# A change to a kernel

A Trainium2 kernel in raw Bass. Each change is traced through the code before it is run; then its result is given, and at the end why.

## The inputs

The reference program's inputs, by name, type and shape:

~~~text
x: float32 [64, 64, 256]
ctx_1024: float32 [64, 64, 128]
fside_BxSx2_0: float32 [64, 64, 2]
L0_attn_Wq: float32 [256, 256]
L0_attn_bq: float32 [256]
L0_attn_Wk: float32 [256, 256]
L0_attn_bk: float32 [256]
L0_attn_Wv: float32 [256, 256]
L0_attn_bv: float32 [256]
L0_attn_Wo: float32 [256, 256]
L0_attn_bo: float32 [256]
L0_xattn_Wq: float32 [256, 256]
L0_xattn_Wkv: float32 [128, 512]
L0_xattn_Wout: float32 [256, 256]
L0_xattn_bout: float32 [256]
L0_ffn_w_gate: float32 [1024, 256]
L0_ffn_w_up: float32 [1024, 256]
L0_ffn_w_down: float32 [256, 1024]
~~~

## The kernel

This version passes the check below. Parts that the changes do not touch are left out, as marked.

~~~python
from contextlib import ExitStack
import concourse.bass as bass
from concourse import mybir
F32 = mybir.dt.float32
F32R = mybir.dt.float32r
F16 = mybir.dt.float16
BF16 = mybir.dt.bfloat16
ALU = mybir.AluOpType
ACT = mybir.ActivationFunctionType
AX_X = mybir.AxisListType.X
P = 128
SEQ = 64
NSEQ = 64
E = 256
CTX = 128
HID = 1024
TOK = 256
NT = NSEQ * SEQ // TOK
BPT = TOK // SEQ
NG = 8
EC = E // P
VW = 64
LN_EPS = 1e-5
M_CLAMP = 60000.0
# ... lines 25 to 30 left out
class Tile:
    def __init__(self, turn, parity):
        self.turn, self.parity = turn, parity
        self.n = turn * 2 + parity
    def back(self, k):
        m = self.parity - k
        return Tile(self.turn + m // 2 if m >= 0 else self.turn - (-m + 1) // 2, m % 2)
def there(t, tiles=NT):
    return not isinstance(t.n, int) or 0 <= t.n < tiles
def nth(t, per_tile, k):
    return t.n * per_tile + k
def dmas(t, count):
# ... lines 43 to 56 stand in the diff
    return nc.tensor.matmul(out, w_lo, x_hi, start=False, stop=last)
def split_weights(nc, parts):
    with nc.semaphore("w_loaded") as loaded, nc.semaphore("w_scaled") as scaled, \
            nc.semaphore("w_hi_done") as hi_done, nc.semaphore("w_lo_done") as lo_done, nc.Block() as block:
        @block.sync
        def _(sp):
            for dram, raw, _, _, _ in parts:
                sp.dma_start(raw, dram).then_inc(loaded, 16)
# ... lines 65 to 74 left out
def rotary_tables(nc, pos_dram, cols_dram, cs_dram):
    n = NSEQ * SEQ
    with ExitStack() as ctx:
# ... lines 78 to 98 left out
        def _(dve):
# ... lines 100 to 115 left out
            nc.vector.tensor_scalar(pos[:], pos[:], cols[:, 1:2], None, ALU.mult).then_inc(step, 1)
# ... lines 117 to 121 left out
def attention(nc, heads, d_head, rope, src, kv_src, w_dram, x_out, consts):
    G = heads // NG
    SPLIT = 3 * d_head * G
    CONST = 0 if rope else SELF_CONST
    ROWS_M = SPLIT + CONST
# ... lines 127 to 133 stand in the diff
        def sb(name, shape, dt):
            return ctx.enter_context(nc.sbuf_tensor(f"{pre}_{name}", shape, dt))
        def ps(name, shape):
            return ctx.enter_context(nc.psum_tensor(f"{pre}_{name}", shape, F32))
        def sem(name):
            return ctx.enter_context(nc.semaphore(f"{pre}_{name}"))
        wq = [sb(f"wq{i}", [P, EC, E], F32R) for i in range(2)]
        wk = [sb(f"wk{i}", [P, KC, E], F32R) for i in range(2)]
        wv = [sb(f"wv{i}", [P, KC, E], F32R) for i in range(2)]
        wo = [sb(f"wo{i}", [P, EC, E], F32R) for i in range(2)]
# ... lines 144 to 149 left out
        qin = None if rope else [sb(f"qin{i}", [P, EC, TOK], F32) for i in range(2)]
        kvin = [sb(f"kvin{i}", [P, KC, TOK], F32) for i in range(2)] if rope else None
        tok_in = [sb(f"tok{i}", [P, 2, E], F32) for i in range(2)]
        tok_a = [sb(f"toka{i}", [P, 2, E], F32) for i in range(2)] if rope else None
        kv_hi = [sb(f"kv_hi{i}", [P, KC, TOK], F32R) for i in range(2)]
        kv_lo = [sb(f"kv_lo{i}", [P, KC, TOK], F32R) for i in range(2)]
        q_hi = [sb("q_hi", [P, EC, TOK], F32R)] if rope else kv_hi
        q_lo = [sb("q_lo", [P, EC, TOK], F32R)] if rope else kv_lo
        qk16 = sb("qk16", [P, 2, 2, EC, TOK], F16)
        if rope:
            cs = [sb(f"cs{i}", [P, 2, TOK], F32) for i in range(2)]
            rot = sb("rot", [P, 2, 3, EC, TOK], F32)
# ... lines 162 to 165 left out
        Vb = [sb(f"Vb{i}", [P, 2, heads, VW], F32) for i in range(2)]
        PT = [sb(f"PT{i}", [P, heads * SEQ], F32) for i in range(2)]
        mx = sb("mx", [P, MCOL], F32)
        mT = sb("mT", [MCOL, P], F16)
        rec = sb("rec", [P, 2, heads // 2, 2], F32)
        On = sb("On", [P, 2, 2, E // 2], F32)
        aT_hi, aT_lo = sb("aT_hi", [P, 2, 2, P], F32R), sb("aT_lo", [P, 2, 2, P], F32R)
        y = sb("y", [P, 2, E], F32)
        stats = sb("stats", [P, 2, 6], F32)
        mv = sb("mv", [P, 2, 2], F32)
        rstd = sb("rstd", [P, 2], F32)
        x_new = [sb(f"xn{i}", [P, 2, E], F32) for i in range(2)]
        bo_bc = sb("bo", [P, E], F32)
        minus_half = sb("mh", [P, 1], F32)
        ident = sb("ident", [P, P], F32)
        if not rope:
# ... lines 182 to 185 left out
            bv_bc = sb("bv", [P, E], F32)
            bqk = sb("bqk", [P, 2, EC], F32)
        psX = [ps(f"psX{i}", [P, 512]) for i in range(2)]
        psM = [ps(f"psM{i}", [P, 512]) for i in range(2)]
        psJ = [ps(f"psJ{i}", [P, 512]) for i in range(2)]
# ... lines 191 to 196 stand in the diff
        s_mask = sem("masks_cast")
        s_split = sem("inputs_split")
        s_qkproj = sem("qk_projected")
        s_hi = sem("qk_high")
        s_lo = sem("qk_low")
        s_vproj = sem("v_projected")
        s_vb = sem("v_placed")
        s_scr = [sem(f"{n}_parts_stored") for n in "qk"]
        s_qr = sem("q_rows_loaded")
        s_k3 = [sem(f"k_rows_loaded{i}") for i in range(2)]
        s_q3 = sem("q_spread")
        s_mscore = sem("max_scores")
        s_mx = sem("maxima")
        s_mtr = sem("maxima_transposed")
        s_mt = sem("maxima_copied")
        s_mrow = [sem(f"shift_rows{i}") for i in range(2)]
        s_xscore = sem("scores")
        s_exp = sem("probs")
        s_pv = sem("pv_done")
        s_rec = sem("sums_inverted")
        s_on = sem("normalised")
        s_atr = sem("attn_transposed")
        s_ahi = sem("attn_high")
        s_alo = sem("attn_low")
        s_proj = sem("out_projected")
        s_xb = sem("residual_biased")
        s_y = sem("residual_added")
        s_stat = sem("stats_done")
        s_var = sem("variance_done")
        s_eps = sem("eps_added")
        s_rstd = sem("rstd_done")
        s_new = sem("normed")
        s_store = [sem(f"out_stored{i}") for i in range(2)]
        if rope:
            s_xtr = sem("input_transposed")
            s_xhi = sem("input_high")
            s_xlo = sem("input_low")
            s_plain = sem("rot_plain")
            s_swap = sem("rot_swapped")
            s_cos = sem("rot_by_cos")
# ... lines 237 to 243 stand in the diff
        const_loads = [(bo_bc[:], consts["bo"]), (ident[:], consts["ident"]), (head_rows[:], consts["head_rows"])]
        if not rope:
            const_loads += [(mask_raw[:, 0], consts["mask_q"]), (mask_raw[:, 1], consts["mask_k"]), (bv_bc[:], consts["bv"]), (bqk[:], consts["bqk"])]
        for i in range(2):
            const_loads += [(K3[i][SPLIT:ROWS_X, :, :], consts["k_rows"])]
            if not rope:
                const_loads += [(Q3[i][SPLIT:ROWS_M], consts["q_rows"])]
# ... lines 251 to 309 stand in the diff
        def _(pool):
            nc.gpsimd.memset(minus_half[:], -0.5).then_inc(s_init, 1)
            for i in range(2):
                nc.gpsimd.memset(Vb[i][:], 0.0).then_inc(s_init, 1)
            pool.wait_ge(s_init, 3)
            if not rope:
                pool.wait_ge(s_const, 16 * len(const_loads))
                nc.gpsimd.tensor_scalar(bqk[:, 0], bqk[:, 0], d_head ** -0.5, None, ALU.mult).then_inc(s_bq, 1)
                pool.wait_ge(s_bq, 1)
            for i in range(2):
                for b in range(2):
                    col = b * (d_head + 1) + d_head
# ... lines 322 to 373 stand in the diff
            if not rope:
                act.wait_ge(s_bq, 1)
            def high_parts(s, o):
                if there(s.back(1)):
                    act.wait_ge(s_scr[o], (s.n) * 16)
                if rope:
                    act.wait_ge(s_rot, nth(s, 2, o + 1))
                    nc.scalar.activation(qk16[:, o, 0], rot[:, o, 1], ACT.Copy).then_inc(s_hi, 1)
                    return
                act.wait_ge(s_qkproj, nth(s, 2, o + 1))
                for ch in range(EC):
                    nc.scalar.activation(qk16[:, o, 0, ch], psJ[o][:, bass.ts(ch, TOK)], ACT.Identity,
                                         bias=bqk[:, o, ch:ch + 1]).then_inc(s_hi, 1)
            def plain(s, o):
                act.wait_ge(s_qkproj, nth(s, 2, o + 1))
                if there(s.back(1)):
                    act.wait_ge(s_swap, nth(s.back(1), 2, o + 1))
                    act.wait_ge(s_cos, nth(s.back(1), 2, o + 1))
                nc.scalar.activation(rot[:, o, 0], psJ[o][:].rearrange("p (c n) -> p c n", c=EC), ACT.Copy,
                                     scale=1.0 if o else d_head ** -0.5).then_inc(s_plain, 1)
            def probs(c, k):
                pr, x = divmod(k, NX)
                act.wait_ge(s_xscore, nth(c, STEPS, k + 1))
                if there(c.back(1)):
                    act.wait_ge(s_pv, nth(c.back(1), 2, pr + 1))
                nc.scalar.activation(PT[pr][:, bass.ts(x, 512)], psX[k % 2][:], ACT.Exp).then_inc(s_exp, 1)
            def attn_high(c, pr):
                act.wait_ge(s_atr, nth(c, 2, pr + 1))
                if there(c.back(1)):
# ... lines 403 to 440 stand in the diff
            dve.wait_ge(s_init, 7)
            if not rope:
                nc.vector.tensor_copy(mask_q[:], mask_raw[:, 0]).then_inc(s_mask, 1)
                nc.vector.tensor_copy(mask_k[:], mask_raw[:, 1]).then_inc(s_mask, 1)
                nc.vector.tensor_copy(ident_bf[:], ident[:]).then_inc(s_mask, 1)
            def spread_q(s):
                i = s.parity
                dve.wait_ge(s_qr, nth(s, 48, 48))
                if there(s.back(2)):
                    dve.wait_ge(s_xscore, nth(s.back(2), STEPS, STEPS))
                for h in range(G):
                    nc.vector.tensor_scalar(Q3[i][0:SPLIT, :, :, bass.ts(h, SEQ)].rearrange("r g b q -> r (g b) q"),
                                            Qr[:].rearrange("r g (b q) -> r (g b) q", q=SEQ), head_rows[:, h:h + 1],
                                            None, ALU.mult).then_inc(s_q3, 1)
            def low_parts(s, o):
                dve.wait_ge(s_hi, nth(s, 4, 2 * o + 2))
                for ch in range(EC):
                    nc.vector.scalar_tensor_tensor(qk16[:, o, 1, ch], psJ[o][:, bass.ts(ch, TOK)],
                                                   bqk[:, o, ch:ch + 1], qk16[:, o, 0, ch],
                                                   ALU.add, ALU.subtract).then_inc(s_lo, 1)
            def swapped_by_sin(s, o):
                dve.wait_ge(s_plain, nth(s, 2, o + 1))
                if there(s.back(1)):
                    dve.wait_ge(s_lo, nth(s.back(1), 2, o + 1))
                    dve.wait_ge(s_hi, nth(s.back(1), 2, o + 1))
# ... lines 466 to 471 stand in the diff
                dve.wait_ge(s_sin, nth(s, 2, o + 1))
                dve.wait_ge(s_cos, nth(s, 2, o + 1))
                nc.vector.tensor_tensor(rot[:, o, 1], rot[:, o, 1], rot[:, o, 2], ALU.add).then_inc(s_rot, 1)
            def maxima(b_, m):
                dve.wait_ge(s_mscore, nth(b_, STEPS, m + 1))
                if m == 0 and there(b_.back(1)):
                    dve.wait_ge(s_mtr, nth(b_.back(1), 1, 1))
                nc.vector.tensor_reduce(mx[:, bass.ts(m, 8)], psM[m % 2][:].rearrange("p (c k) -> p c k", k=SEQ),
                                        AX_X, ALU.max).then_inc(s_mx, 1)
            def normalise(c, pr):
# ... lines 482 to 488 left out
                nc.vector.tensor_tensor(
                    On[:, pr].rearrange("p b (h e) -> p b h e", e=d_head),
                    o[:, :, :, 0:d_head].rearrange("p h b e -> p b h e"),
                    rec[:, pr].rearrange("p h (b e) -> p b h e", e=1).to_broadcast([P, 2, heads // 2, d_head]),
                    ALU.mult).then_inc(s_on, 1)
            def attn_low(c, pr):
                dve.wait_ge(s_ahi, nth(c, 2, pr + 1))
                nc.vector.tensor_tensor(aT_lo[:, pr].rearrange("p r (b q) -> p b r q", b=2), aT_ps(),
                                        aT_hi[:, pr].bitcast(F32).rearrange("p r (b q) -> p b r q", b=2),
                                        ALU.subtract).then_inc(s_alo, 1)
            def place_v(s):
                dve.wait_ge(s_vproj, nth(s, 1, 1))
# ... lines 501 to 568 stand in the diff
            pe.wait_ge(s_init, 7)
            if not rope:
                pe.wait_ge(s_mask, 3)
            def qk_copied(s, o):
                if rope:
                    pe.wait_ge(s_plain, nth(s, 2, o + 1))
                else:
                    pe.wait_ge(s_lo, nth(s, 4, 2 * o + 2))
            def project(s, o):
                w, hi, lo = (wk, kv_hi, kv_lo) if o else (wq, q_hi, q_lo)
                x_hi, x_lo = (hi[s.parity], lo[s.parity]) if o or not rope else (hi[0], lo[0])
                n_k = KC if o else EC
                for ch in range(EC):
                    for k in range(n_k):
                        last = mm3(nc, psJ[o][:, bass.ts(ch, TOK)], w[0][:, k, bass.ts(ch, P)],
                                   w[1][:, k, bass.ts(ch, P)], x_hi[:, k], x_lo[:, k], k == 0, k == n_k - 1)
                last.then_inc(s_qkproj, 1)
            def max_scores(b_, m):
# ... lines 587 to 595 left out
                for k in range(8):
                    g, b, a = (m * 8 + k) // (BPT * G // 2), (m * 8 + k) // (G // 2) % BPT, k % (G // 2)
                    last = nc.tensor.matmul(out[:, bass.ts(k, SEQ)], Q3[i][0:ROWS_M, g, b, bass.ts(a, P)],
# ... lines 599 to 601 left out
            def scores(c, k):
# ... lines 603 to 606 left out
                if k == 0:
                    pe.wait_ge(s_mrow[i], dmas(c, 1))
                if not rope:
                    nc.tensor.matmul(out[:], ident_bf[:], mask_k[:], start=True, stop=True, skip_group_check=True)
                n_g = 8 // G
                for b in range(2):
                    for n in range(n_g):
                        g, b4 = x * n_g + n, 2 * pr + b
                        last = nc.tensor.matmul(out[b * SEQ:(b + 1) * SEQ, bass.ts(n, G * SEQ)],
                                                K3[i][0:ROWS_X, g, i_chunk[b4]], Q3[i][0:ROWS_X, g, b4],
# ... lines 617 to 634 stand in the diff
            def transpose_attn(c, pr):
                pe.wait_ge(s_on, nth(c, 2, pr + 1))
                for b in range(2):
                    last = nc.tensor.transpose(psJ[0][:, bass.ts(b, P)], On[:, pr, b], ident[:])
                last.then_inc(s_atr, 1)
# ... lines 640 to 730 stand in the diff
    NTF = NSEQ * SEQ // N
    HC = HID // P
    with ExitStack() as ctx:
# ... lines 734 to 737 left out
        def sem(name):
            return ctx.enter_context(nc.semaphore(f"f_{name}"))
        wg = [sb(f"wg{i}", [P, EC, HID], F32R) for i in range(2)]
# ... lines 741 to 756 left out
        mv = sb("mv", [P, FT, 2], F32)
        rstd = sb("rstd", [P, FT], F32)
        x_new = [sb(f"xn{i}", [P, FT, E], F32) for i in range(2)]
        minus_half = sb("mh", [P, FT], F32)
        ident = sb("ident", [P, P], F32)
# ... lines 762 to 767 left out
        s_in = [sem(f"in_loaded{i}") for i in range(2)]
        s_res = [sem(f"res_loaded{i}") for i in range(2)]
        s_xtr = sem("input_transposed")
        s_xhi = sem("input_high")
        s_xlo = sem("input_low")
# ... lines 773 to 779 left out
        s_y = sem("residual_added")
        s_stat = sem("stats_done")
        s_var = sem("variance_done")
        s_eps = sem("eps_added")
        s_rstd = sem("rstd_done")
        s_new = sem("normed")
        s_store = [sem(f"out_stored{i}") for i in range(2)]
# ... lines 787 to 936 left out
    cs = nc.dram_tensor("cos_sin", [2, P, NSEQ * SEQ], F32, kind="Internal").ap()
# ... lines 938 to 1026 left out
~~~

## The check

Each version is built for the chip and then run in the instruction-level simulator with its race detector on. The run must end, and the outputs must be finite and agree with the reference within bounds. A version can fail by a data race, a semaphore race, a deadlock, NaN or inf, wrong values, a read of memory that it has not written, or a refusal by the build. The simulator fills memory that was never written with NaN and refuses most reads of bytes that still belong to an earlier tile. The race detector takes semaphore waits and drains, with what follows from them, as order. Queue order serves between TensorE's matmuls and transposes, except in the row-tile case below; on another engine it does not order a compute instruction's write after an earlier compute instruction's read, whatever the distance. It also counts as data races, when nothing orders them, two engines on one PSUM bank and 32-partition quadrant, reads included; two matmuls from different row tiles of one tiling mode into one bank and quadrant; and two Pool instructions in which different Q7 cores both read or both write the same 16 partitions, the cores being counted from each operand's start partition. A wait on an engine's compute instruction covers its earlier compute instructions. Most reads of SBUF or PSUM bytes last written under another tensor's name are refused, padding included.

## Change 1, to the kernel above

~~~diff
--- before.py
+++ after.py
@@ -43,14 +43,15 @@
     return (t.turn + 1) * (16 * count)
 def waits_alone(eng):
     eng.nop(nofuse=True)
-def run_slots(eng, slot, first, last, tiles=NT):
-    for s in range(first):
-        slot(Tile(s // 2, s % 2))
-    with eng.Fori(first // 2, tiles // 2) as turn:
+def run_slots(eng, slot, loop_from, last, tiles=NT, first=0):
+    def peeled(slots):
+        for s in slots:
+            slot(Tile(s // 2, s % 2))
+    peeled(range(first, loop_from))
+    with eng.Fori(loop_from // 2, tiles // 2 - 1) as turn:
         for parity in range(2):
             slot(Tile(turn, parity))
-    for s in range(tiles, last + 1):
-        slot(Tile(s // 2, s % 2))
+    peeled(range(tiles - 2, last + 1))
 def mm3(nc, out, w_hi, w_lo, x_hi, x_lo, first, last):
     nc.tensor.matmul(out, w_hi, x_hi, start=first, stop=False)
     nc.tensor.matmul(out, w_hi, x_lo, start=False, stop=False)
@@ -127,7 +128,7 @@
     ROWS_X = ROWS_M + 1
     NX = heads * SEQ // 512
     MCOL = NG * BPT * G // 2
-    POB = heads * VW // 2 // 512
+    OW = 28 if rope else VW
     KC = 1 if rope else EC
     pre = "x" if rope else "s"
     with ExitStack() as ctx:
@@ -191,6 +192,7 @@
         psO = ps("psO", [P, 2, 512])
         s_const = sem("const_loaded")
         s_in = [sem(f"in_loaded{i}") for i in range(2)]
+        s_cs = [sem(f"cos_sin_loaded{i}") for i in range(2)]
         s_tok = [sem(f"tok_loaded{i}") for i in range(2)]
         s_init = sem("buffers_set")
         s_bq = sem("bq_scaled")
@@ -237,7 +239,7 @@
             s_sin = sem("rot_by_sin")
             s_rot = sem("rotated")
         scratch = consts["scratch"]
-        n_in = 3 if rope else 1
+        n_in = 2 if rope else 1
         hi_per = 2 if rope else 4
         STEPS = 2 * NX
         i_chunk = [slice(SEQ * b, SEQ * (b + 1)) for b in range(BPT)]
@@ -251,59 +253,62 @@
         def aT_ps():
             return psJ[0][:, 0:2 * P].rearrange("p (b r q) -> p b r q", b=2, r=2)
         def po(pr):
-            banks = psO[:] if POB == 2 else psO[:, pr:pr + 1, :]
-            return banks.rearrange("p b (h w) -> p (b h) w", w=VW)[:, :, 0:2 * (d_head + 1)].rearrange(
+            return psO[:, pr, 0:OW * heads // 2].rearrange("p (h w) -> p h w", w=OW)[:, :, 0:2 * (d_head + 1)].rearrange(
                 "p h (b e) -> p h b e", e=d_head + 1)
         block = ctx.enter_context(nc.Block())
         @block.sync
         def _(sp):
             for dst, dram in const_loads:
                 sp.dma_start(dst, dram).then_inc(s_const, 16)
-            def slot(u):
-                v, w, c, i = u.back(1), u.back(2), u.back(3), u.parity
-                if there(u):
-                    if there(w):
-                        sp.wait_ge(s_split, nth(w, 2, 2))
+            def slot(s):
+                e, f, c, d = s.back(-1), s.back(-2), s.back(2), s.back(3)
+                i = s.parity
+                if there(f):
+                    if there(s):
+                        sp.wait_ge(s_split, nth(s, 2, 2))
                         if rope:
                             waits_alone(sp)
-                            sp.wait_ge(s_xtr, nth(w, 1, 1))
-                            sp.wait_ge(s_cos, nth(w, 2, 2))
-                            sp.wait_ge(s_sin, nth(w, 2, 2))
+                            sp.wait_ge(s_xtr, nth(s, 1, 1))
                         waits_alone(sp)
                     if rope:
-                        sp.dma_start(kvin[i][:], kv_src[:, :, bass.ds(u.n * TOK, TOK)]).then_inc(s_in[i], 16)
-                        sp.dma_start(cs[i][:], consts["cs"][:, :, bass.ds(u.n * TOK, TOK)]).then_inc(s_in[i], 16)
-                        sp.dma_start(tok_a[i][:], src["tok"][u.n]).then_inc(s_in[i], 16)
+                        sp.dma_start(kvin[i][:], kv_src[:, :, bass.ds(f.n * TOK, TOK)]).then_inc(s_in[i], 16)
+                        sp.dma_start(tok_a[i][:], src["tok"][f.n]).then_inc(s_in[i], 16)
                     else:
-                        sp.dma_start(qin[i][:], src["T"][:, :, bass.ds(u.n * TOK, TOK)]).then_inc(s_in[i], 16)
-                if there(v):
-                    i = v.parity
-                    if there(v.back(2)):
-                        sp.wait_ge(s_k3[i], dmas(v.back(2), 3))
+                        sp.dma_start(qin[i][:], src["T"][:, :, bass.ds(f.n * TOK, TOK)]).then_inc(s_in[i], 16)
+                if rope and there(e):
+                    if there(s.back(1)):
+                        sp.wait_ge(s_cos, nth(s.back(1), 2, 2))
+                        waits_alone(sp)
+                        sp.wait_ge(s_sin, nth(s.back(1), 2, 2))
+                        waits_alone(sp)
+                    sp.dma_start(cs[1 - i][:], consts["cs"][:, :, bass.ds(e.n * TOK, TOK)]).then_inc(s_cs[1 - i], 16)
+                if there(c):
+                    if there(c.back(2)):
+                        sp.wait_ge(s_y, nth(c.back(2), 2, 2))
+                        waits_alone(sp)
+                    sp.dma_start(tok_in[i][:], src["tok"][c.n]).then_inc(s_tok[i], 16)
+                if there(s):
+                    if there(c):
+                        sp.wait_ge(s_k3[i], dmas(c, 3))
                     for o in range(2):
-                        sp.wait_ge(s_hi, nth(v, hi_per, hi_per // 2 * (o + 1)))
-                        sp.wait_ge(s_lo, nth(v, hi_per, hi_per // 2 * (o + 1)))
+                        sp.wait_ge(s_hi, nth(s, hi_per, hi_per // 2 * (o + 1)))
+                        sp.wait_ge(s_lo, nth(s, hi_per, hi_per // 2 * (o + 1)))
                         sp.dma_start(scratch[i, o].rearrange("r g a n -> g r (a n)"),
                                      qk16[:, o].rearrange("p a c n -> p (a c n)")).then_inc(s_scr[o], 16)
-                        sp.wait_ge(s_scr[o], (v.n + 1) * 16)
-                        if there(v.back(2)):
+                        sp.wait_ge(s_scr[o], (s.n + 1) * 16)
+                        if there(c):
                             if o:
-                                sp.wait_ge(s_xscore, nth(v.back(2), STEPS, STEPS))
+                                sp.wait_ge(s_xscore, nth(c, STEPS, STEPS))
                             else:
-                                sp.wait_ge(s_q3, nth(v.back(1), G, G))
+                                sp.wait_ge(s_q3, nth(s.back(1), G, G))
                         for k, part in enumerate(((0, 1, 0), (0, 0, 1))[o]):
                             to = (Qr, K3[i])[o][bass.ts(k, E // NG)].rearrange("r g n -> r (g n)")
                             sp.dma_start(to, scratch[i, o, :, :, part]).then_inc((s_qr, s_k3[i])[o], 16)
-                if there(w):
-                    if there(w.back(2)):
-                        sp.wait_ge(s_y, nth(w.back(2), 2, 2))
-                        waits_alone(sp)
-                    sp.dma_start(tok_in[w.parity][:], src["tok"][w.n]).then_inc(s_tok[w.parity], 16)
-                if there(c):
-                    sp.wait_ge(s_new, nth(c, 2, 2))
+                if there(d):
+                    sp.wait_ge(s_new, nth(d, 2, 2))
                     waits_alone(sp)
-                    sp.dma_start(x_out[c.n], x_new[c.parity][:]).then_inc(s_store[c.parity], 16)
-            run_slots(sp, slot, 4, NT + 2)
+                    sp.dma_start(x_out[d.n], x_new[1 - i][:]).then_inc(s_store[1 - i], 16)
+            run_slots(sp, slot, 4, NT + 2, first=-2)
             for i in range(2):
                 sp.wait_ge(s_store[i], 16 * NT // 2)
         @block.gpsimd
@@ -322,52 +327,66 @@
                     nc.gpsimd.memset(Vb[i][b * SEQ:(b + 1) * SEQ, :, :, col:col + 1], 1.0).then_inc(s_init, 1)
                     pool.wait_ge(s_init, 4 + 2 * i + b)
             pool.wait_ge(s_const, 16 * len(const_loads))
-            def slot(u):
-                v, c, i = u.back(1), u.back(3), u.parity
-                if there(u):
-                    pool.wait_ge(s_in[i], dmas(u, n_in))
-                    if there(u.back(2)):
-                        pool.wait_ge(s_vproj, nth(u.back(2), 1, 1))
-                    waits_alone(pool)
-                    raw = kvin[i] if rope else qin[i]
-                    nc.gpsimd.tensor_copy(kv_hi[i][:], raw[:]).then_inc(s_split, 1)
-                    pool.wait_ge(s_split, nth(u, 2, 1))
-                    nc.gpsimd.tensor_tensor(kv_lo[i][:], raw[:], kv_hi[i][:].bitcast(F32),
-                                            ALU.subtract).then_inc(s_split, 1)
-                if rope and there(v):
-                    cos = cs[v.parity][:, 0:1, :].to_broadcast([P, EC, TOK])
-                    for o in range(2):
-                        pool.wait_ge(s_plain, nth(v, 2, o + 1))
-                        if there(v.back(1)):
-                            pool.wait_ge(s_rot, nth(v.back(1), 2, o + 1))
-                        nc.gpsimd.tensor_tensor(rot[:, o, 2], rot[:, o, 0], cos, ALU.mult).then_inc(s_cos, 1)
-                        pool.wait_ge(s_rot, nth(v, 2, o + 1))
-                        pool.wait_ge(s_hi, nth(v, 2, o + 1))
-                        if there(v.back(1)):
-                            pool.wait_ge(s_scr[o], v.n * 16)
-                        nc.gpsimd.tensor_tensor(qk16[:, o, 1], rot[:, o, 1], qk16[:, o, 0],
-                                                ALU.subtract).then_inc(s_lo, 1)
+            def by_cos(s, o):
+                pool.wait_ge(s_plain, nth(s, 2, o + 1))
+                if o == 0:
+                    pool.wait_ge(s_cs[s.parity], dmas(s, 1))
+                if there(s.back(1)):
+                    pool.wait_ge(s_rot, nth(s.back(1), 2, o + 1))
+                nc.gpsimd.tensor_tensor(rot[:, o, 2], rot[:, o, 0],
+                                        cs[s.parity][:, 0:1, :].to_broadcast([P, EC, TOK]), ALU.mult).then_inc(s_cos, 1)
+            def low_parts(s, o):
+                pool.wait_ge(s_rot, nth(s, 2, o + 1))
+                pool.wait_ge(s_hi, nth(s, 2, o + 1))
+                if there(s.back(1)):
+                    pool.wait_ge(s_scr[o], s.n * 16)
+                nc.gpsimd.tensor_tensor(qk16[:, o, 1], rot[:, o, 1], qk16[:, o, 0], ALU.subtract).then_inc(s_lo, 1)
+            def split_input(s):
+                i = s.parity
+                pool.wait_ge(s_in[i], dmas(s, n_in))
+                if there(s.back(2)):
+                    pool.wait_ge(s_vproj, nth(s.back(2), 1, 1))
+                waits_alone(pool)
+                raw = kvin[i] if rope else qin[i]
+                nc.gpsimd.tensor_copy(kv_hi[i][:], raw[:]).then_inc(s_split, 1)
+                pool.wait_ge(s_split, nth(s, 2, 1))
+                nc.gpsimd.tensor_tensor(kv_lo[i][:], raw[:], kv_hi[i][:].bitcast(F32), ALU.subtract).then_inc(s_split, 1)
+            def add_out_bias(c):
+                i = c.parity
+                pool.wait_ge(s_tok[i], dmas(c, 1))
+                nc.gpsimd.tensor_tensor(tok_in[i][:], tok_in[i][:],
+                                        bo_bc[:].rearrange("p (o n) -> p o n", o=1).to_broadcast([P, 2, E]),
+                                        ALU.add).then_inc(s_xb, 1)
+            def layer_norm(c, pr):
+                pool.wait_ge(s_var, nth(c, 2, pr + 1))
+                waits_alone(pool)
+                nc.gpsimd.tensor_scalar(rstd[:, pr:pr + 1], mv[:, pr, 1:2], LN_EPS, None, ALU.add).then_inc(s_eps, 1)
+                pool.wait_ge(s_eps, nth(c, 2, pr + 1))
+                nc.gpsimd.tensor_tensor(rstd[:, pr:pr + 1], rstd[:, pr:pr + 1], minus_half[:],
+                                        ALU.pow).then_inc(s_rstd, 1)
+                pool.wait_ge(s_rstd, nth(c, 2, pr + 1))
+                if pr == 0 and there(c.back(2)):
+                    pool.wait_ge(s_store[c.parity], dmas(c.back(2), 1))
+                waits_alone(pool)
+                nc.gpsimd.tensor_scalar(x_new[c.parity][:, pr], y[:, pr], mv[:, pr, 0:1], rstd[:, pr:pr + 1],
+                                        ALU.subtract, ALU.mult).then_inc(s_new, 1)
+            def slot(s):
+                e, c, d = s.back(-1), s.back(2), s.back(3)
+                if rope and there(s):
+                    by_cos(s, 0)
+                    by_cos(s, 1)
+                    low_parts(s, 0)
                 if there(c):
-                    i = c.parity
-                    pool.wait_ge(s_tok[i], dmas(c, 1))
-                    nc.gpsimd.tensor_tensor(tok_in[i][:], tok_in[i][:],
-                                            bo_bc[:].rearrange("p (o n) -> p o n", o=1).to_broadcast([P, 2, E]),
-                                            ALU.add).then_inc(s_xb, 1)
-                    for pr in range(2):
-                        pool.wait_ge(s_var, nth(c, 2, pr + 1))
-                        waits_alone(pool)
-                        nc.gpsimd.tensor_scalar(rstd[:, pr:pr + 1], mv[:, pr, 1:2], LN_EPS, None,
-                                                ALU.add).then_inc(s_eps, 1)
-                        pool.wait_ge(s_eps, nth(c, 2, pr + 1))
-                        nc.gpsimd.tensor_tensor(rstd[:, pr:pr + 1], rstd[:, pr:pr + 1], minus_half[:],
-                                                ALU.pow).then_inc(s_rstd, 1)
-                        pool.wait_ge(s_rstd, nth(c, 2, pr + 1))
-                        if pr == 0 and there(c.back(2)):
-                            pool.wait_ge(s_store[i], dmas(c.back(2), 1))
-                        waits_alone(pool)
-                        nc.gpsimd.tensor_scalar(x_new[i][:, pr], y[:, pr], mv[:, pr, 0:1], rstd[:, pr:pr + 1],
-                                                ALU.subtract, ALU.mult).then_inc(s_new, 1)
-            run_slots(pool, slot, 6, NT + 2)
+                    add_out_bias(c)
+                if there(d):
+                    layer_norm(d, 1)
+                if rope and there(s):
+                    low_parts(s, 1)
+                if there(e):
+                    split_input(e)
+                if there(c):
+                    layer_norm(c, 0)
+            run_slots(pool, slot, 6, NT + 2, first=-1)
         @block.scalar
         def _(act):
             act.wait_ge(s_const, 16 * len(const_loads))
@@ -403,38 +422,47 @@
                     act.wait_ge(s_proj, nth(c.back(1), 2, pr + 1))
                 nc.scalar.activation(aT_hi[:, pr].rearrange("p r (b q) -> p b r q", b=2), aT_ps(),
                                      ACT.Copy).then_inc(s_ahi, 1)
+            def input_high(e):
+                act.wait_ge(s_xtr, nth(e, 1, 1))
+                if there(e.back(1)):
+                    act.wait_ge(s_qkproj, nth(e.back(1), 2, 1))
+                nc.scalar.activation(q_hi[0][:], psJ[1][:].rearrange("p (c n) -> p c n", c=EC),
+                                     ACT.Copy).then_inc(s_xhi, 1)
+            def place_v(s):
+                act.wait_ge(s_vproj, nth(s, 1, 1))
+                for b in range(2):
+                    rows = slice(b * SEQ, (b + 1) * SEQ)
+                    nc.scalar.activation(Vb[s.parity][rows, :, :, b * (d_head + 1):b * (d_head + 1) + d_head],
+                                         psJ[1][rows, :].rearrange("p (r h e) -> p r h e", r=2, e=d_head),
+                                         ACT.Copy).then_inc(s_vb, 1)
             def slot(s):
-                b_, c = s.back(1), s.back(2)
+                e, b_, c, d = s.back(-1), s.back(1), s.back(2), s.back(3)
                 if there(s):
-                    if rope:
-                        act.wait_ge(s_xtr, nth(s, 1, 1))
-                        nc.scalar.activation(q_hi[0][:], psM[0][:].rearrange("p (c n) -> p c n", c=EC),
-                                             ACT.Copy).then_inc(s_xhi, 1)
-                        plain(s, 0)
-                    else:
+                    plain(s, 0) if rope else high_parts(s, 0)
+                for k in range(NX):
+                    if there(c):
+                        probs(c, k)
+                    if k == 0 and there(s):
+                        plain(s, 1) if rope else high_parts(s, 1)
+                    if k == 1 and there(s) and rope:
                         high_parts(s, 0)
-                if there(c):
-                    for k in range(NX):
+                    if k == NX - 2 and there(d):
+                        attn_high(d, 1)
+                if rope and there(b_):
+                    place_v(b_)
+                if rope and there(s):
+                    high_parts(s, 1)
+                for k in range(NX, STEPS):
+                    if there(c):
                         probs(c, k)
-                if there(s):
-                    if rope:
-                        high_parts(s, 0)
-                        plain(s, 1)
-                    else:
-                        high_parts(s, 1)
-                if there(c):
-                    for k in range(NX, STEPS):
-                        probs(c, k)
-                if there(s) and rope:
-                    high_parts(s, 1)
-                if there(c):
-                    attn_high(c, 0)
+                        if k == NX + NX // 2 - 1:
+                            attn_high(c, 0)
+                if rope and there(e):
+                    input_high(e)
                 if there(b_):
                     act.wait_ge(s_mt, nth(b_, 1, 1))
                     act.dma_start(Q3[b_.parity][ROWS_M:ROWS_X], mT[:]).then_inc(s_mrow[b_.parity], 16)
-                if there(c):
-                    attn_high(c, 1)
-            run_slots(act, slot, 4, NT + 1)
+            run_slots(act, slot, 4, NT + 2, first=-1)
         @block.vector
         def _(dve):
             dve.wait_ge(s_const, 16 * len(const_loads))
@@ -466,6 +494,8 @@
                 waits_alone(dve)
                 nc.vector.stream_shuffle(rot[:, o, 1], rot[:, o, 0], [n ^ 1 for n in range(32)]).then_inc(s_swap, 1)
                 dve.wait_ge(s_swap, nth(s, 2, o + 1))
+                if o == 0:
+                    dve.wait_ge(s_cs[s.parity], dmas(s, 1))
                 nc.vector.tensor_tensor(rot[:, o, 1], rot[:, o, 1],
                                         cs[s.parity][:, 1:2, :].to_broadcast([P, EC, TOK]), ALU.mult).then_inc(s_sin, 1)
             def rotated(s, o):
@@ -501,68 +531,69 @@
                 for b in range(2):
                     rows = slice(b * SEQ, (b + 1) * SEQ)
                     out = Vb[s.parity][rows, :, :, b * (d_head + 1):b * (d_head + 1) + d_head]
-                    v = psJ[0][rows, :].rearrange("p (r h e) -> p r h e", r=2, e=d_head)
-                    if rope:
-                        nc.vector.tensor_copy(out, v).then_inc(s_vb, 1)
-                    else:
-                        bias = bv_bc[rows, :].rearrange("p (r h e) -> p r h e", r=1, e=d_head)
-                        nc.vector.tensor_tensor(out, v, bias.to_broadcast([SEQ, 2, heads, d_head]),
-                                                ALU.add).then_inc(s_vb, 1)
+                    v = psJ[1][rows, :].rearrange("p (r h e) -> p r h e", r=2, e=d_head)
+                    bias = bv_bc[rows, :].rearrange("p (r h e) -> p r h e", r=1, e=d_head)
+                    nc.vector.tensor_tensor(out, v, bias.to_broadcast([SEQ, 2, heads, d_head]),
+                                            ALU.add).then_inc(s_vb, 1)
             def residual(c, pr):
                 dve.wait_ge(s_proj, nth(c, 2, pr + 1))
                 dve.wait_ge(s_xb, nth(c, 1, 1))
                 if there(c.back(1)):
                     dve.wait_ge(s_new, nth(c.back(1), 2, pr + 1))
-                nc.vector.tensor_tensor(y[:, pr], psJ[1][:, 0:E], tok_in[c.parity][:, pr], ALU.add).then_inc(s_y, 1)
+                nc.vector.tensor_tensor(y[:, pr], psJ[0][:, 0:E], tok_in[c.parity][:, pr], ALU.add).then_inc(s_y, 1)
                 dve.wait_ge(s_y, nth(c, 2, pr + 1))
                 nc.vector.bn_stats(stats[:, pr], y[:, pr]).then_inc(s_stat, 1)
                 dve.wait_ge(s_stat, nth(c, 2, pr + 1))
                 waits_alone(dve)
                 nc.vector.bn_aggr(mv[:, pr], stats[:, pr]).then_inc(s_var, 1)
+            def input_low(e):
+                dve.wait_ge(s_xhi, nth(e, 1, 1))
+                nc.vector.tensor_tensor(q_lo[0][:], psJ[1][:].rearrange("p (c n) -> p c n", c=EC),
+                                        q_hi[0][:].bitcast(F32), ALU.subtract).then_inc(s_xlo, 1)
+            def shifts(b_):
+                dve.wait_ge(s_mtr, nth(b_, 1, 1))
+                if there(b_.back(1)):
+                    dve.wait_ge(s_mrow[1 - b_.parity], dmas(b_.back(1), 1))
+                nc.vector.tensor_scalar(mT[:], psJ[0][0:MCOL, 0:P], M_CLAMP, -M_CLAMP,
+                                        ALU.min, ALU.max).then_inc(s_mt, 1)
             def slot(s):
-                b_, c = s.back(1), s.back(2)
-                if there(s):
-                    if rope:
-                        dve.wait_ge(s_xhi, nth(s, 1, 1))
-                        nc.vector.tensor_tensor(q_lo[0][:], psM[0][:].rearrange("p (c n) -> p c n", c=EC),
-                                                q_hi[0][:].bitcast(F32), ALU.subtract).then_inc(s_xlo, 1)
+                e, b_, c, d = s.back(-1), s.back(1), s.back(2), s.back(3)
+                if there(s) and not rope:
+                    low_parts(s, 0)
+                for k in range(NX):
+                    if k == 1 and there(s):
+                        rotated(s, 0) if rope else low_parts(s, 1)
+                    if k == NX - 1 and there(d):
+                        attn_low(d, 1)
+                    if there(b_):
+                        maxima(b_, k)
+                    if k == 0 and there(s) and rope:
                         swapped_by_sin(s, 0)
-                    else:
-                        low_parts(s, 0)
-                if there(b_):
-                    for m in range(NX):
-                        maxima(b_, m)
-                if there(s):
-                    if rope:
-                        rotated(s, 0)
-                        swapped_by_sin(s, 1)
-                    else:
-                        low_parts(s, 1)
+                if there(d):
+                    residual(d, 1)
+                if rope and there(s):
+                    swapped_by_sin(s, 1)
+                    rotated(s, 1)
+                if not rope and there(b_):
+                    place_v(b_)
                 if there(c):
                     normalise(c, 0)
+                for k in range(NX, STEPS):
+                    if there(b_):
+                        maxima(b_, k)
+                    if k == NX + NX // 2 - 1 and there(c):
+                        attn_low(c, 0)
+                if there(c):
+                    residual(c, 0)
                 if there(b_):
-                    for m in range(NX, STEPS):
-                        maxima(b_, m)
-                if there(s) and rope:
-                    rotated(s, 1)
-                if there(c):
-                    attn_low(c, 0)
-                if there(b_):
-                    dve.wait_ge(s_mtr, nth(b_, 1, 1))
-                    if there(b_.back(1)):
-                        dve.wait_ge(s_mrow[1 - b_.parity], dmas(b_.back(1), 1))
-                    nc.vector.tensor_scalar(mT[:], psJ[1][0:MCOL, 0:P], M_CLAMP, -M_CLAMP,
-                                            ALU.min, ALU.max).then_inc(s_mt, 1)
+                    shifts(b_)
+                if rope and there(e):
+                    input_low(e)
+                if there(s):
+                    spread_q(s)
                 if there(c):
                     normalise(c, 1)
-                if there(s):
-                    place_v(s)
-                    spread_q(s)
-                if there(c):
-                    residual(c, 0)
-                    attn_low(c, 1)
-                    residual(c, 1)
-            run_slots(dve, slot, 4, NT + 1)
+            run_slots(dve, slot, 4, NT + 2, first=-1)
         @block.tensor
         def _(pe):
             pe.wait_ge(s_const, 16 * len(const_loads))
@@ -617,18 +648,14 @@
                                                 start=rope and n == 0, stop=True, skip_group_check=True)
                 last.then_inc(s_xscore, 1)
             def attend(c, pr):
-                if POB == 1:
-                    if there(c.back(1)):
-                        pe.wait_ge(s_on, nth(c.back(1), 2, pr + 1))
-                elif pr or there(c.back(1)):
-                    pe.wait_ge(s_on, nth(c, 2, pr))
+                if there(c.back(1)):
+                    pe.wait_ge(s_on, nth(c.back(1), 2, pr + 1))
                 pe.wait_ge(s_vb, nth(c, 2, 2))
                 for h in range(heads):
                     if h % 8 == 0:
                         pe.wait_ge(s_exp, nth(c, STEPS, pr * NX + h // 8 + 1))
-                    bank, col = divmod(h // 2, 512 // VW)
-                    last = nc.tensor.matmul(psO[(h % 2) * SEQ:(h % 2 + 1) * SEQ, pr if POB == 1 else bank,
-                                                bass.ts(col, VW)],
+                    col = h // 2 * OW
+                    last = nc.tensor.matmul(psO[(h % 2) * SEQ:(h % 2 + 1) * SEQ, pr, col:col + VW],
                                             PT[pr][:, bass.ts(h, SEQ)], Vb[c.parity][:, pr, h, :],
                                             start=True, stop=True, skip_group_check=True)
                 last.then_inc(s_pv, 1)
@@ -640,91 +667,98 @@
             def project_out(c, pr):
                 pe.wait_ge(s_alo, nth(c, 2, pr + 1))
                 for r in range(2):
-                    last = mm3(nc, psJ[1][:, 0:E], aT_hi[:, pr, r], aT_lo[:, pr, r], wo[0][:, r], wo[1][:, r],
+                    last = mm3(nc, psJ[0][:, 0:E], aT_hi[:, pr, r], aT_lo[:, pr, r], wo[0][:, r], wo[1][:, r],
                                r == 0, r == 1)
                 last.then_inc(s_proj, 1)
+            def transpose_input(e):
+                pe.wait_ge(s_in[e.parity], dmas(e, n_in))
+                if there(e.back(2)):
+                    pe.wait_ge(s_vb, nth(e.back(2), 2, 2))
+                elif there(e.back(1)):
+                    qk_copied(e.back(1), 1)
+                for r in range(2):
+                    for ch in range(EC):
+                        last = nc.tensor.transpose(psJ[1][:, ch * TOK + r * P:ch * TOK + (r + 1) * P],
+                                                   tok_a[e.parity][:, r, bass.ts(ch, P)], ident[:])
+                last.then_inc(s_xtr, 1)
+            def project_v(s):
+                for pr in range(2):
+                    for k in range(KC):
+                        x = bass.ts(pr, P)
+                        last = mm3(nc, psJ[1][:, bass.ts(pr, E)], kv_hi[s.parity][:, k, x], kv_lo[s.parity][:, k, x],
+                                   wv[0][:, k], wv[1][:, k], k == 0, k == KC - 1)
+                last.then_inc(s_vproj, 1)
+            def transpose_maxima(b_):
+                pe.wait_ge(s_mx, nth(b_, STEPS, STEPS))
+                waits_alone(pe)
+                nc.tensor.transpose(psJ[0][0:MCOL, 0:P], mx[:], ident[:]).then_inc(s_mtr, 1)
             def slot(s):
-                b_, c, d = s.back(1), s.back(2), s.back(3)
+                e, b_, c, d = s.back(-1), s.back(1), s.back(2), s.back(3)
                 if there(s):
                     if rope:
-                        pe.wait_ge(s_in[s.parity], dmas(s, n_in))
-                        if there(c):
-                            pe.wait_ge(s_mx, nth(c, STEPS, STEPS - 1))
-                        elif there(b_):
-                            pe.wait_ge(s_xlo, nth(b_, 1, 1))
-                        if there(b_):
-                            pe.wait_ge(s_qkproj, nth(b_, 2, 2))
-                        for r in range(2):
-                            for ch in range(EC):
-                                last = nc.tensor.transpose(psM[0][:, ch * TOK + r * P:ch * TOK + (r + 1) * P],
-                                                           tok_a[s.parity][:, r, bass.ts(ch, P)], ident[:])
-                        last.then_inc(s_xtr, 1)
                         pe.wait_ge(s_xlo, nth(s, 1, 1))
                     else:
                         pe.wait_ge(s_split, nth(s, 2, 2))
-                    if there(d):
-                        pe.wait_ge(s_alo, nth(d, 2, 2))
-                    if there(b_):
-                        pe.wait_ge(s_vb, nth(b_, 2, 2))
+                    if there(c):
+                        pe.wait_ge(s_mt, nth(c, 1, 1))
+                    elif there(b_):
+                        qk_copied(b_, 0)
                     project(s, 0)
                 for k in range(NX):
+                    if k == 1 and there(s):
+                        if rope:
+                            pe.wait_ge(s_split, nth(s, 2, 2))
+                        elif there(c):
+                            pe.wait_ge(s_vb, nth(c, 2, 2))
+                        elif there(b_):
+                            qk_copied(b_, 1)
+                        project(s, 1)
+                    if k == NX - 1 and there(d):
+                        if there(s):
+                            qk_copied(s, 0)
+                        elif there(c):
+                            pe.wait_ge(s_mt, nth(c, 1, 1))
+                        else:
+                            pe.wait_ge(s_y, nth(d, 2, 1))
+                        transpose_attn(d, 1)
                     if there(c):
                         scores(c, k)
                     if there(b_):
                         max_scores(b_, k)
-                if there(s):
-                    if rope:
-                        pe.wait_ge(s_split, nth(s, 2, 2))
-                    if there(d):
-                        pe.wait_ge(s_y, nth(d, 2, 2))
-                    if there(c):
-                        pe.wait_ge(s_mt, nth(c, 1, 1))
-                    if there(b_):
-                        qk_copied(b_, 1)
-                    project(s, 1)
+                if there(d):
+                    project_out(d, 1)
+                if there(b_):
+                    if there(s):
+                        qk_copied(s, 1)
+                    elif there(c):
+                        pe.wait_ge(s_vb, nth(c, 2, 2))
+                    project_v(b_)
                 if there(c):
                     attend(c, 0)
                 for k in range(NX, STEPS):
+                    if k == NX + NX // 2 and there(c):
+                        if there(d):
+                            pe.wait_ge(s_y, nth(d, 2, 2))
+                        elif there(s):
+                            qk_copied(s, 0)
+                        transpose_attn(c, 0)
                     if there(c):
                         scores(c, k)
                     if there(b_):
                         max_scores(b_, k)
                 if there(c):
-                    if there(s):
+                    project_out(c, 0)
+                if rope and there(e):
+                    transpose_input(e)
+                if there(b_):
+                    if there(c):
+                        pe.wait_ge(s_y, nth(c, 2, 1))
+                    elif there(s):
                         qk_copied(s, 0)
-                    transpose_attn(c, 0)
-                if there(b_):
-                    if there(s):
-                        qk_copied(s, 1)
-                    if there(d):
-                        pe.wait_ge(s_y, nth(d, 2, 2))
-                    pe.wait_ge(s_mx, nth(b_, STEPS, STEPS))
-                    waits_alone(pe)
-                    nc.tensor.transpose(psJ[1][0:MCOL, 0:P], mx[:], ident[:]).then_inc(s_mtr, 1)
+                    transpose_maxima(b_)
                 if there(c):
                     attend(c, 1)
-                if there(s):
-                    qk_copied(s, 0)
-                    if there(c):
-                        pe.wait_ge(s_alo, nth(c, 2, 1))
-                    for pr in range(2):
-                        for k in range(KC):
-                            x = bass.ts(pr, P)
-                            last = mm3(nc, psJ[0][:, bass.ts(pr, E)], kv_hi[s.parity][:, k, x], kv_lo[s.parity][:, k, x],
-                                       wv[0][:, k], wv[1][:, k], k == 0, k == KC - 1)
-                    last.then_inc(s_vproj, 1)
-                if there(c):
-                    if there(b_):
-                        pe.wait_ge(s_mt, nth(b_, 1, 1))
-                    elif there(d):
-                        pe.wait_ge(s_y, nth(d, 2, 2))
-                    project_out(c, 0)
-                    if there(s):
-                        pe.wait_ge(s_vb, nth(s, 2, 2))
-                    transpose_attn(c, 1)
-                    pe.wait_ge(s_y, nth(c, 2, 1))
-                    project_out(c, 1)
-            run_slots(pe, slot, 4, NT + 1)
+            run_slots(pe, slot, 4, NT + 2, first=-1)
 def ffn(nc, x_in, w_dram, out, consts):
     FT = 4
     N = FT * P
~~~

### Trace

1. Hunks, in order.
   - `run_slots`: new `first`; loop ends at `tiles // 2 - 1`; tail starts at `tiles - 2`.
   - `OW` replaces `POB`: pitch of heads in psO.
   - New semaphores `s_cs[2]`; `n_in` 3 to 2.
   - `po`: one psO bank per pair.
   - SP slot: loads two tiles ahead (kvin, tok_a, qin), cs one ahead, tok_in at c, store at d.
   - Pool slot: reordered, input split one tile ahead, pair 1's layer norm one slot later.
   - Act: `input_high`, `place_v` (rope) added, pair 1's `attn_high` moved to d.
   - DVE: `s_cs` wait, `input_low`, `shifts`, reordering.
   - PE: `attend` columns; psJ[0] now takes q, attention, output and maxima; psJ[1] takes k, v and input transposes; psM[0] loses the input.

2. Do the slots cover each tile once? NT = 16. Most engines: peeled -1..3, loop turns 2..6 = slots 4..13, peeled 14..18. Pool loops turns 3..6 after -1..5. `Tile(-1, 1)` has n = -1; `back(-1)` at parity 1 gives turn + 1, parity 0. In the loop `there` is always true, so s = 4..13 must have real neighbours: f ≤ 15, d ≥ 1, `c.back(2)` ≥ 0, `d.back(1)` ≥ 0. All exist. Slot 18 does d = 15 everywhere. The ffn's own calls are left out; with 8 tiles (4096/512) a loop start of 6 would give an empty Fori, whose treatment no printed line settles.

3. psO. The old `POB` and the `psJ` view fit rope with heads 32, d_head 8, and self with 16, 16. Rope: 16 columns of pitch 28 use 448; the last matmul writes 420..483, within 512. Does a 64-wide write at pitch 28 spoil a neighbour? Heads go upward, each with `start=True`, so a later head overwrites an earlier tail, and nothing touches the earlier head's 18 columns below it. Self: 8 × 64 = 512, 34 used. The wait `s_on` of (c-1, pr) frees bank pr, and the other pair sits in another bank.

4. SP buffers. kvin and tok_a of f = s+2 replace tile s: `s_split` 2s+2 covers both Pool reads, `s_xtr` s+1 the PE read. `s_in` needs 32 per tile, two DMAs, agreeing with `n_in`; both waiters have passed before the next increments. cs[1-i] for s+1 replaces s-1, guarded by `s_cos` and `s_sin` 2(s-1)+2. Those users waited on `s_cs` first: Pool and DVE at o = 0. tok_in of c waits `s_y` 2 of c-2. The x_new store is at d, parity 1-i, after `s_new` 2d+2; `layer_norm(c, 0)` waits for the store of c-2 = s-4, issued in slot s-1.

5. psJ[0] in slot s, PE order: project(s,0), transpose_attn(d,1), project_out(d,1), transpose_attn(c,0), project_out(c,0), transpose_maxima(b_). Gates before each: `s_mt` of c (slot s-1's shifts); `qk_copied(s, 0)`; `s_alo` 2d+2; `s_y` 2d+2; `s_alo` 2c+1; `s_y` 2c+1. Each is the last reader of the preceding write, and Act's read precedes DVE's through `s_ahi`. Edges: slot 1 uses `qk_copied(0, 0)`, slot 2's attention `qk_copied(2, 0)`, slot 16 and 17 `s_mt` of 14 and 15, slot 18 `s_y` 31. Every one names the last reader.

6. psJ[1]: input of s, k of s, v of b_, input of e. `s_xlo` of s closes Act's and DVE's reads before project(s,1) in rope; in self `s_vb` of c does. Then `qk_copied(s, 1)` before `project_v`, and `s_vb` of `e.back(2)` = b_ before the transposes. Slot 0: tile 1's transposes wait `qk_copied(0, 1)`; slot -1 is the first use. Slot 16: `s_vb` of 14 before v of 15. No bank is shared by two engines unordered.

7. Rope's `place_v` now runs on Act, which is not shown waiting for `s_init`. Could it race with Pool's Vb memsets? It waits `s_vproj`, and PE waited `s_init` 7 beforehand, so the order is transitive. The old reader, attend(s-3), is ahead of project_v on PE; the Trainium skill's PSUM page says matmuls complete in program order, so `s_vproj` covers it. Two increments per tile agree with `nth(c, 2, 2)`. ScalarE may read PSUM and write SBUF; the views have three free dims as `attn_high` has.

8. q_hi and q_lo are single. `input_high(e)` waits `s_qkproj` 2s+1, i.e. project(s,0); `input_low` follows `s_xhi`. kv_hi[e] was last read by project_v(s-1), awaited by `s_vproj` s. Closed.

9. Deadlock, rope, NX = 4, middle slot. PE: q, scores0/max0, k, scores1/max1, scores2/max2, transpose(d,1), scores3/max3. Act: plain0, probs0, plain1, probs1, high0, probs2, attn_high(d,1), probs3. DVE: maxima0, swapped0, rotated0, maxima1, maxima2, attn_low(d,1), maxima3. high0 needs rotated0, which needs Pool's by_cos(s,0), which needs plain0: no ring. The transpose precedes scores3, so probs3 after attn_high is satisfied. Second half: PE transposes (c,0) before scores6/max6; Act does attn_high after probs5, DVE attn_low after maxima5; normalise(c,0) precedes maxima4 and follows attend(c,0). Then Pool's split(e) needs v of s-1, already issued, and layer_norm(c,0) needs residual(c,0) of the same slot.

10. Deadlock, self, NX = 2: k = 1 does project(s,1), transpose(d,1), scores1. Act at k = 0: probs0, high1, attn_high(d,1), then probs1. DVE at k = 1: low1, attn_low(d,1), maxima1. Second half: hook at k = 3 on PE, after k = 2 on Act and DVE. Consistent. SP in slot s waits for scores of c before loading K3, and PE needs K3 of s only in slot s+1; of SP's loads in the slot, spread_q needs only the Qr loads issued earlier.

11. Counter order with pair 1 delayed: (d,1) = 2d+2 precedes (c,0) = 2d+3 on PE, Act, DVE and Pool, so `s_atr`, `s_ahi`, `s_alo`, `s_proj`, `s_y`, `s_var`, `s_eps`, `s_new` remain monotone. y, stats and mv are freed by `s_new` of (c-1, pr); rstd through `s_var`; On and aT through `s_atr`/`s_proj` chains. mT waits `s_mrow` of b_-1, and Q3's shift row was last read by scores(s-3), already seen by Act's probs.

12. No fault emerges. The riskiest new access is the input transpose into psJ[1] one tile ahead, closed by `pe.wait_ge(s_vb, nth(e.back(2), 2, 2))` and by `s_xlo` afterwards. What remains is the unseen ffn calls and the hidden waits in max_scores and scores. The forecast is a pass.

Verdict before the run: it passes the check (chance of passing: 85 in 100).

### Result

The version passed the check.

## Why change 1 passed

A near version failed with a data race:

~~~text
RaceCondition: Single-core race (core 0)
WRITE(s_Vb0) without proper synchronization with prior op READ(s_Vb0) which is PE instruction #243, but this WRITE is only synchronized with PE instructions through #242.
Prior Instruction I-1911 :  PE Matmult wait:S[s_probs]>=3 out=[dt.float32@s_psO_set+512:[[1024, 64], [1, 64]]] in=[dt.float32@s_Vb0_set+1024:[[2048, 128], [1, 64]], dt.float32@s_PT1_set:[[1024, 128], [1, 64]]] start_tensor_calc=True stop_tensor_calc=True tile_size=(128, 64) tile_position=(0, 0) 
[cut]
~~~

From that version to this one (the hunks that bear on the fault; 4 others are left out):

~~~diff
--- before.py
+++ after.py
@@ -572,11 +572,9 @@
                 if there(d):
                     residual(d, 1)
-                if rope:
-                    if there(s):
-                        swapped_by_sin(s, 1)
-                    if there(e):
-                        input_low(e)
-                    if there(s):
-                        rotated(s, 1)
+                if rope and there(s):
+                    swapped_by_sin(s, 1)
+                    rotated(s, 1)
+                if not rope and there(b_):
+                    place_v(b_)
                 if there(c):
                     normalise(c, 0)
@@ -590,7 +588,7 @@
                 if there(b_):
                     shifts(b_)
+                if rope and there(e):
+                    input_low(e)
                 if there(s):
-                    if not rope:
-                        place_v(s)
                     spread_q(s)
                 if there(c):
@@ -726,6 +728,10 @@
                 if there(d):
                     project_out(d, 1)
-                if rope and there(e):
-                    transpose_input(e)
+                if there(b_):
+                    if there(s):
+                        qk_copied(s, 1)
+                    elif there(c):
+                        pe.wait_ge(s_vb, nth(c, 2, 2))
+                    project_v(b_)
                 if there(c):
                     attend(c, 0)
@@ -743,10 +749,6 @@
                 if there(c):
                     project_out(c, 0)
-                if there(s):
-                    if rope and there(e):
-                        pe.wait_ge(s_xlo, nth(e, 1, 1))
-                    else:
-                        qk_copied(s, 1)
-                    project_v(s)
+                if rope and there(e):
+                    transpose_input(e)
                 if there(b_):
                     if there(c):
~~~

The easiest place to break is the reuse of `Vb[s.parity]` between tiles two apart. `place_v` itself guards its write only with `wait_ge(s_vproj, nth(s, 1, 1))`, and that wait covers the old reader only where PE issues `project_v` after it.

In this version `project_v(b_)` stands before `attend(c, 0)`. In slot s it handles tile s-1; the last reader of that buffer, attend(s-3, 1), was issued in slot s-1. The check lets a wait on an engine's compute instruction cover its earlier compute instructions, and the Trainium skill's PSUM page says matmuls complete in program order.

The near version issued `project_v(s)` after `project_out(c, 0)` and before `attend(c, 1)`. I-1911 reads Vb0 at +1024 (16 heads × 64, so pair 1) and waits probs >= 3, which is 0·4 + 2 + 0 + 1: tile 0, head 0. That is attend(0, 1) in slot 2.

The write is likely DVE's `place_v(s)` of tile 2, since the message does not name it. `shifts(b_)` had just waited on `s_mtr`, so #242 is likely the maxima transpose, with the attend at #243 uncovered.

On a chip. No chip run of this version is shown, and a pass in the simulator leaves that open.

The trace in hindsight. The forecast was right. Step 7 decided it: "The old reader, attend(s-3), is ahead of project_v on PE" is the very order the near version lacked. It was written for rope's Act copy, but self's DVE `place_v(b_)` has the same `s_vproj` wait and PE order. Recounted values such as slots 4..13, columns 420..483, `s_y` 31 and 2d+2 before 2d+3 hold. Step 12 ranked the input transpose riskiest, while the run that failed pointed at Vb. Steps 2 and 12 left the ffn calls open, and steps 10 and 12 leaned on left-out lines of `max_scores` and `scores`; the pass settles those for the check.

To carry over. When a reordering moves a producer matmul whose semaphore is the only guard on a buffer's rewrite, check that the buffer's last reader two tiles back is issued on that engine before the producer, not after it in the same slot.
